# A change to a kernel

A Trainium2 kernel in raw Bass. Each change is traced through the code before it is run; then its result is given, and at the end why.

## The kernel

This version passes the check below. Parts that the changes do not touch are left out, as marked.

~~~python
from contextlib import ExitStack
import concourse.bass as bass
from concourse import mybir
F32 = mybir.dt.float32
F32R = mybir.dt.float32r
F16 = mybir.dt.float16
I32 = mybir.dt.int32
U32 = mybir.dt.uint32
ALU = mybir.AluOpType
ACT = mybir.ActivationFunctionType
AX = mybir.AxisListType
P = 128
# ... lines 13 to 15 left out
class Counter:
    def __init__(self, sem):
        self.sem, self.value = sem, 0
    def mark(self, instruction, by=1):
        instruction.then_inc(self.sem, by)
        self.value += by
        return self, self.value
class Waits:
    def __init__(self):
        self.seen = {}
    def __call__(self, engine, *marks):
        for mark in marks:
            if mark is None:
                continue
            counter, value = mark
            key = (engine.engine, counter.sem.name)
            if self.seen.get(key, 0) < value:
                engine.wait_ge(counter.sem, value)
                self.seen[key] = value
def rsqrt_step(v, wait, done, y, t, x, ready, i):
    wait(v, ready)
# ... lines 37 to 53 left out
def rsqrt_steps(nc, wait, done, y, t, x, ready):
    for i in range(RSQRT_STEPS):
        ready = rsqrt_step(nc.vector, wait, done, y, t, x, ready, i)
    return ready
def build_program(nc, x, ctx, g_xattn, g_ffn, w_q, w_k, w_v, w_router, w_gate_up, w_down,
                  w_sh_gate_up, w_sh_down, out, stage="all"):
    B, N, D = x.shape
    M = ctx.shape[1]
    HD = 16
    H = D // HD
    KD = D // P
# ... lines 65 to 68 left out
    MT = [(r, min(P, M - r)) for r in range(0, M, P)]
    NMT = len(MT)
    VW = 2 * HD + 1
    SCALE = float(HD) ** -0.5
    MULT, ADD, SUB = ALU.mult, ALU.add, ALU.subtract
    stack = ExitStack()
    with stack:
        def sb(name, shape, dt, scope=None):
            return (scope or stack).enter_context(nc.sbuf_tensor(name, shape, dt))
        def counter(name):
            return Counter(stack.enter_context(nc.semaphore(name)))
        bank = [stack.enter_context(nc.psum_tensor(f"bank{i}", [P, 512], F32)) for i in range(8)]
        wait = Waits()
        pe, act, dve, pool = (counter(n) for n in ("pe_done", "act_done", "dve_done", "pool_done"))
        PE, ACTE, DVE, POOL, SP = nc.tensor, nc.scalar, nc.vector, nc.gpsimd, nc.sync
        ident32 = sb("ident32", [P, P], F32)
        ident16 = sb("ident16", [P, P], F16)
        gates = sb("gates", [P, 2], F32)
        x_all = sb("x_all", [N, B, D], F32)
# ... lines 88 to 100 left out
        XC = B // len(x_in)
# ... lines 102 to 108 left out
        def layer_norm_stats(b0, nb, ready):
            wait(DVE, ready)
# ... lines 111 to 119 left out
        bank_free = [None] * 8
# ... lines 121 to 127 left out
        if stage == "x1":
            st = counter("stores")
            wait(SP, *x1_done)
            s = st.mark(SP.dma_start(out.rearrange("b n d -> n b d"), x_all[:]), 16)
            wait(SP, s)
# ... lines 133 to 135 left out
        nc.all_engine_barrier()
        for _ in moe:
# ... lines 138 to 156 left out
def attention(env):
    (nc, stack, sb, counter, bank, wait, pe, act, dve, pool, PE, ACTE, DVE, POOL, SP, B, N, D, M, HD,
     H, KD, HPAIR, HROW, GH, NG, MT, NMT, VW, SCALE, MULT, ADD, SUB) = (env[k] for k in (
        "nc stack sb counter bank wait pe act dve pool PE ACTE DVE POOL SP B N D M HD H KD HPAIR "
# ... lines 161 to 163 left out
    x_all, ln_mv, ln_rstd, gates, gates_loaded, load_x, XC, x1_done, ctx = (
        env[k] for k in "x_all ln_mv ln_rstd gates gates_loaded load_x XC x1_done ctx".split())
    scope = ExitStack()
    with scope:
# ... lines 168 to 172 left out
        NRAW = 5
        raw = [carve(P, [D], F32) for i in range(NRAW)]
        raw_in = [counter(f"raw_in{i}") for i in range(NRAW)]
# ... lines 176 to 203 left out
        bank_free = env["bank_free"]
        n_raw = 0
        def load_rows(src):
# ... lines 207 to 209 left out
            wait(SP, raw_free[i])
            ready = raw_in[i].mark(SP.dma_start(raw[i][0:src.shape[0], :], src), 16)
# ... lines 212 to 237 left out
        def weight_on_pe(n):
            i, ready = w_loaded[n]
            bk = w_bank[n]
            wait(PE, ready, bank_free[bk])
# ... lines 242 to 254 left out
        for _ in range(NRAW):
# ... lines 256 to 262 left out
        SLOTS = len(units)
# ... lines 264 to 266 left out
        mark = {}
# ... lines 268 to 274 left out
        def transpose_source(slot, b, t):
            side = t % 2
            rows = MT[t][1] if t < NMT else N
            def on_pe():
                if t < NMT:
                    i, ready = ctx_loaded[b, t]
                    src = raw[i][0:rows, :]
                else:
                    src, ready = xn[:], mark["xn", b]
                bk = mark["bank", b, t] = next_tr_bank()
                wait(PE, ready, bank_free[bk])
# ... lines 286 to 297 left out
            def on_act():
                psum, hi, lo = views()
                wait(ACTE, mark["T", b, t], mark.get(("src free", side)))
# ... lines 301 to 309 left out
        def project(slots, b, t, weight):
            side = t % 2
            rows = MT[t][1] if t < NMT else N
# ... lines 313 to 315 left out
            def on_pe(n):
                k, a, c = products[n]
                if n == 0:
                    mark["bank", name] = bk = next_prj_bank()
                    wait(PE, mark["src", b, t], bank_free[bk])
# ... lines 321 to 326 left out
        def take_heads(slot, b, t, weight):
            rows, dst = (MT[t][1], k_raw[0:MT[t][1], t, :]) if t < NMT else (N, q_raw[:])
# ... lines 329 to 333 left out
            def take_square():
                wait(ACTE, mark.get("square free"))
# ... lines 336 to 345 left out
        def take_values(slot, b, t):
# ... lines 347 to 351 left out
            def on_act():
                wait(ACTE, mark[name], mark.get(("values", b - 3)))
# ... lines 354 to 360 left out
        def normalise_x(slot, b):
            def on_dve():
                wait(DVE, mark["stats", b // XC], mark.get("xn free"))
# ... lines 364 to 366 left out
        def rms_factors(slots, b):
# ... lines 368 to 372 left out
            def step(i):
                engine, done = (DVE, dve) if i == 0 else (POOL, pool)
                mark["rms", b] = rsqrt_step(engine, wait, done, rms[b % 2][:], rms_tmp[:], s,
# ... lines 376 to 379 left out
        def make_pack(slot, b, t):
            if t < NMT:
                rows, src, pack, places, low_place = MT[t][1], k_raw[:, t, :], k_pack[t], (0, 2 * HD), HD
            else:
                rows, src, pack, places, low_place = N, q_raw[:], q_pack, (0, HD), 2 * HD
            n = normed[t % 2][0:rows, :]
            nh = n.rearrange("p (h d) -> p h d", d=HD)
            def scale():
                wait(DVE, mark["rms", b], mark["raw", b, t], mark.get(("normed free", t % 2)))
# ... lines 389 to 406 left out
        def transpose_pack(slot, b, t, half):
            pack, rows = (k_pack[t], P) if t < NMT else (q_pack, N)
# ... lines 409 to 412 left out
            def on_pe():
                bk = mark[name] = next_tr_bank()
                wait(PE, mark["pack", b, t], bank_free[bk])
# ... lines 416 to 420 left out
            def on_act():
                wait(ACTE, mark["pack T", b, t, half], mark.get(("scored", b - 2)))
# ... lines 423 to 437 left out
        def scores(s):
            b, g, t = unit(s)
            bk = sc_banks[s % 2]
            wait(PE, mark["kT", b], bank_free[bk])
# ... lines 442 to 447 left out
        def exp_scores(s):
            bk = sc_banks[s % 2]
            i = s // 2 % NPR
            wait(ACTE, mark["scores", s % 2], mark.get(("probs free", i)))
# ... lines 452 to 454 left out
        def split_high(s):
            i = (s - 2) // 2 % NPR
            wait(DVE, mark["probs", i], mark.get(("split free", i)))
# ... lines 458 to 461 left out
            mark["split", i] = mark["probs free", i] = dve.mark(DVE.tensor_tensor(
                probs_lo[i][:, :, :, 0:N], probs[i][:], probs_hi[i][:, :, :, 0:N], SUB))
        def weighted_values(s):
# ... lines 465 to 468 left out
            wait(PE, mark["split", i], mark["v", b], bank_free[bk])
# ... lines 470 to 478 left out
        def take_outputs(b, g, heads_free):
            bk = pv_banks[g % 2]
            wait(ACTE, mark["values", b], heads_free())
# ... lines 482 to 484 left out
        def finish_attention(slot, b):
            o = heads_out[:, :, 0:HD]
            xb = x_all[:, b, :].rearrange("p (h d) -> p h d", d=HD)
            def invert():
                wait(DVE, mark["heads", b], mark["gates"])
# ... lines 490 to 507 left out
        pj_slots = [n * SLOTS // (PJ * len(projections)) for n in range(PJ * len(projections))]
        for j in range(KD):
            at(-2 * SLOTS + T_SLOTS[0] - KD + j, "pe", weight_on_pe, early + j)
            at(-2 * SLOTS + T_SLOTS[0] - KD + j + 1, "act", weight_on_act, early + j)
            at(-2 * SLOTS + T_SLOTS[0] - KD + j + 2, "dve", weight_on_dve, early + j)
# ... lines 513 to 516 left out
        def gate_factors():
            wait(ACTE, gates_loaded)
            mark["gates"] = act.mark(ACTE.activation(gates[:], gates[:], ACT.Tanh))
        at(-SLOTS, "act", gate_factors)
        for i in range(B // XC):
            at(-2 * SLOTS + 2 + 4 * i, "pe", request_x, i)
            at(-2 * SLOTS + 10 + 7 * i, "dve", x_stats, i)
        for b in range(-2, B):
            w0 = SLOTS * b
            c, d = b + 1, b + 2
            if d < B:
# ... lines 528 to 530 left out
                for i, (t, weight) in enumerate(projections):
# ... lines 532 to 538 left out
                rms_factors([w0 + SLOTS + s for s in RMS_SLOTS], d)
            if 0 <= c < B:
# ... lines 541 to 544 left out
            if b >= 0:
# ... lines 546 to 548 left out
                finish_attention(w0 + SLOTS + PV_LAG + 1, b)
        def x1_stats(b):
            wait(DVE, x1_done[b])
            m = dve.mark(DVE.bn_stats(env["ln_stats"][:, b, :], x_all[:, b, :]))
            wait(DVE, m)
            mark["x1 mv", b] = dve.mark(DVE.bn_aggr(ln_mv[:, b, :], env["ln_stats"][:, b, :]))
        def x1_var(c):
            ch = slice(XC * c, XC * c + XC)
            wait(DVE, *[mark["x1 mv", b] for b in range(XC * c, XC * c + XC)])
            mark["x1 rstd", c] = dve.mark(DVE.tensor_scalar(
                env["ln_var"][:, ch], ln_mv[:, ch, 1], LN_EPS, None, ADD))
        def x1_rstd(c, i):
            ch = slice(XC * c, XC * c + XC)
            engine, done = (DVE, dve) if i == 0 else (POOL, pool)
            mark["x1 rstd", c] = env["rstd_ready"][c] = rsqrt_step(
                engine, wait, done, ln_rstd[:, ch], env["ln_tmp"][:, ch], env["ln_var"][:, ch],
                mark["x1 rstd", c], i)
        moe, moe_at = env["moe"], env["moe_at"]
        for b in range(B):
            at(SLOTS * (b + 1) + X1_SLOT, "dve", x1_stats, b)
        for c in range(B // XC):
            s0 = SLOTS * XC * (c + 1) + X1_SLOT + 1
# ... lines 571 to 576 left out
        def free_arena():
            next(moe)
            moe.send((mark["prj", B - 1, NMT, "q"], mark["square free"], mark["scaled", B - 1, NMT]))
        s0 = SLOTS * (B - 2) + PACK_SLOTS[NMT] + 1
        at(s0, "pe", free_arena)
        for slot in range(s0 + 1, SLOTS * B):
# ... lines 583 to 586 left out
        for s in range(min(slot for slot, _ in agenda), max(slot for slot, _ in agenda) + 1):
# ... lines 588 to 602 left out
def feed_forward(env):
    (nc, stack, sb, counter, bank, PE, ACTE, DVE, POOL, SP, B, N, D, KD, MULT, ADD, SUB) = (
        env[k] for k in "nc stack sb counter bank PE ACTE DVE POOL SP B N D KD MULT ADD SUB".split())
    wait, pe, act, dve, pool, bank_free = (env[k] for k in "wait pe act dve pool bank_free".split())
    ident32, x_all, gates, out = (env[k] for k in "ident32 x_all gates out".split())
    ln_stats, ln_mv, ln_var, ln_rstd, ln_tmp = (
        env[k] for k in "ln_stats ln_mv ln_var ln_rstd ln_tmp".split())
    rstd_ready = env["rstd_ready"]
    w_router, w_gate_up, w_down, w_sh_gate_up, w_sh_down = (
        env[k] for k in "w_router w_gate_up w_down w_sh_gate_up w_sh_down".split())
    E, F = w_down.shape[0], w_down.shape[1]
    T = B * N
    CT = 4
    NCH = B // CT
    CW = CT * N
    FQ = 256
    NQ = F // FQ
    KF = FQ // P
    SLOTS = 2 * P
    MAX_SWEEPS = -(-T // SLOTS)
# ... lines 623 to 629 stand in the diff
        def buf(name, shape, dt):
            return sb(name, shape, dt, scope)
        carve_f32r, carve = carver(env["arena_f32r"]), carver(env["arena_f32"])
        NRAW = 4
        PART = KD * FQ
        raw = [carve(P, [PART], F32) for i in range(2)]
        w_split = [[[carve_f32r(P, [PART], F32R) for _ in range(2)] for _ in range(3)]]
        xnT = [[carve_f32r(P, [KD, CW], F32R) for _ in range(2)] for _ in range(2)]
        wrT = [carve_f32r(P, [KD, P], F32R) for _ in range(2)]
        rows = [carve(P, [D], F32) for i in range(4)]
        logitsT = carve(E, [CW], F32)
        logits = carve(N, [CT, E], F32)
        top = carve(N, [CT, E], F32)
        top_index = carve(N, [CT, E], U32)
        expert = carve(N, [CT], F32)
        gate = carve(N, [CT], F32)
        gate_rstd = carve(N, [CT], F32)
        onehot = carve(N, [CT, E], F16)
        counted = carve(N, [2, E], F16)
        chunk_count = carve(N, [E], F32)
        place = carve(N, [CT, E], F32)
        slot_f = carve(N, [CT], F32)
        slot = carve(N, [B], I32)
        token_id = carve(N, [B], I32)
        columns = carve(N, [E], F32)
        list_base = carve(N, [E], F32)
        before = carve(N, [N], F16)
        ones16 = carve(N, [N], F16)
        sweep_edges = carve(1, [MAX_SWEEPS], F32)
        sweeps_f = carve(1, [2], F32)
        sweeps = carve(1, [1], I32)
        none_fill = carve(P, [E * CAP // P], I32)
        list_ids = carve(P, [E, NT], I32)
        arena_free = yield
        for engine in (SP, ACTE, DVE, POOL):
            wait(engine, *arena_free)
        m = pool.mark(POOL.iota(token_id[:], [[N, B]], base=0, channel_multiplier=1))
        m = pool.mark(POOL.iota(columns[:], [[1, E]], base=0, channel_multiplier=0,
# ... lines 668 to 674 stand in the diff
        POOL.memset(ones16[:], 1.0)
        POOL.memset(counted[:], 0.0)
        for t in rows:
            m = pool.mark(POOL.memset(t[:], 0.0))
        wait(POOL, m)
        m = pool.mark(POOL.affine_select(out=before[:], in_=ones16[:], compare_op=ALU.is_gt, fill=0.0,
                                         base=0, pattern=[[1, N]], channel_multiplier=-1))
        constants_ready = m
        lists_io = counter("lists_io")
        wait(POOL, filled)
        lists_cleared = lists_io.mark(POOL.dma_start(
            lists.rearrange("(p c) o -> p (c o)", p=P), none_fill[:]), 16)
        yield
        NUNIT = 1
        def unit_parts(gate_up, down, q):
            g = gate_up.rearrange("(k p) f -> p k f", p=P)
            d = down.rearrange("(k p) n -> p k n", p=P)
            return [g[:, :, FQ * q:FQ * q + FQ], g[:, :, F + FQ * q:F + FQ * q + FQ],
                    d[:, KF * q:KF * q + KF, :]]
        class WeightStream:
            def __init__(self, parts, raw_in, wait, act, dve):
                self.parts, self.raw_in = parts, raw_in
                self.wait, self.act, self.dve = wait, act, dve
                self.loaded, self.n_split = [], 0
                self.raw_free = [None] * NRAW
                self.unit_free = [None] * 3
                self.ready = {}
                self.load(len(raw))
            def load(self, n):
                for part in self.parts[len(self.loaded):len(self.loaded) + n]:
                    i = len(self.loaded) % NRAW
                    self.wait(SP, self.raw_free[i])
                    dst = raw[i][:].rearrange("p (a c) -> p a c", a=part.shape[1])
                    self.loaded.append(self.raw_in[i].mark(SP.dma_start(dst, part), 16))
            def split(self, n, reload=True):
                for _ in range(min(n, len(self.parts) - self.n_split)):
                    part = self.n_split
                    self.n_split += 1
                    i = part % NRAW
                    u, which = divmod(part, 3)
                    hi, lo = w_split[u % NUNIT][which]
                    self.wait(ACTE, self.loaded[part], self.unit_free[u % NUNIT])
                    high = self.act.mark(ACTE.activation(hi[:], raw[i][:], ACT.Copy))
                    self.wait(DVE, high)
                    low = self.dve.mark(DVE.tensor_tensor(lo[:], raw[i][:], hi[:].bitcast(F32), SUB))
                    self.raw_free[i] = self.ready[part] = low
# ... lines 721 to 728 stand in the diff
            nonlocal n_bank
            n_bank += 1
            return ring[n_bank % len(ring)]
        def transpose_rows(src, n_rows, dst, ready, dst_free=None):
            bk = next_bank()
            wait(PE, ready, bank_free[bk])
            for k in range(KD):
                tr = PE.transpose(bank[bk][:, P * k:P * k + n_rows], src[:, P * k:P * k + P],
                                  ident32[0:n_rows, 0:n_rows])
            transposed = pe.mark(tr)
            psum = bank[bk][:].rearrange("p (k r) -> p k r", k=KD)[:, :, 0:n_rows]
            wait(ACTE, transposed, dst_free)
            high = act.mark(ACTE.activation(dst[0], psum, ACT.Copy))
            wait(DVE, high)
            low = dve.mark(DVE.tensor_tensor(dst[1], psum, dst[0].bitcast(F32), SUB))
            bank_free[bk] = low
            return low, transposed
        router_in = counter("router_in")
        wait(SP, constants_ready)
        router_loaded = router_in.mark(SP.dma_start(rows[0][0:E, :], w_router), 16)
        wait(DVE, constants_ready)
        for t in wrT:
            m = dve.mark(DVE.tensor_copy(t[:], rows[1][:].rearrange("p (k c) -> p k c", k=KD)))
        yield
        router_ready, transposed = transpose_rows(rows[0][0:E, :], E, [t[:, :, 0:E] for t in wrT],
                                                  router_loaded, m)
        rows_free = [transposed, None, None, None]
        n_rows = 0
        wait(PE, constants_ready)
        yield
        rows_out = [counter(f"rows_out{i}") for i in range(4)]
        table_io = counter("table_io")
        xnT_ready = [None] * NCH
        xs_done = [None] * NCH
        small_free = {}
# ... lines 764 to 767 left out
        def route(c):
            b0 = CT * c
            s = slice(b0, b0 + CT)
            r, bk = [None] * CT, [None] * CT
            normal, transposed, high = [None] * CT, [None] * CT, [None] * CT
            for step in range(CT + 3):
                j = step
                if j < CT:
                    r[j] = i = next_rows()
                    wait(DVE, rstd_ready[c], rows_free[i])
                    normal[j] = dve.mark(DVE.tensor_scalar(
                        rows[i][0:N, :], x_all[:, b0 + j, :], ln_mv[:, b0 + j, 0:1],
                        ln_rstd[:, b0 + j:b0 + j + 1], SUB, MULT))
                j = step - 3
                if 0 <= j < CT:
                    psum = bank[bk[j]][:].rearrange("p (k r) -> p k r", k=KD)[:, :, 0:N]
                    hi, lo = (t[:, :, N * j:N * j + N] for t in xnT[c])
                    wait(DVE, high[j])
                    xnT_ready[c] = bank_free[bk[j]] = dve.mark(
                        DVE.tensor_tensor(lo, psum, hi.bitcast(F32), SUB))
                j = step - 2
                if 0 <= j < CT:
                    psum = bank[bk[j]][:].rearrange("p (k r) -> p k r", k=KD)[:, :, 0:N]
                    wait(ACTE, transposed[j])
                    high[j] = act.mark(ACTE.activation(xnT[c][0][:, :, N * j:N * j + N], psum, ACT.Copy))
                j = step - 1
                if 0 <= j < CT:
                    bk[j] = next_bank()
                    wait(PE, normal[j], bank_free[bk[j]])
                    for k in range(KD):
                        tr = PE.transpose(bank[bk[j]][:, P * k:P * k + N],
                                          rows[r[j]][0:N, P * k:P * k + P], ident32[0:N, 0:N])
                    transposed[j] = rows_free[r[j]] = pe.mark(tr)
                yield
            bk = next_bank()
            wait(PE, xnT_ready[c], router_ready, bank_free[bk])
            for k in range(KD):
                for n, (a, x) in enumerate(((0, 0), (0, 1), (1, 0))):
                    mm = PE.matmul(bank[bk][:, 0:CW], wrT[a][:, k, :], xnT[c][x][:, k, :],
                                   start=(k == 0 and n == 0), stop=(k == KD - 1 and n == 2))
            m = pe.mark(mm)
            wait(ACTE, m, small_free.get("logitsT"))
            bank_free[bk] = m = act.mark(ACTE.activation(logitsT[:], bank[bk][0:E, 0:CW], ACT.Copy))
            yield
            bk = next_bank()
            wait(PE, m, bank_free[bk])
            for j in range(CT):
                tr = PE.transpose(bank[bk][0:N, E * j:E * j + E], logitsT[:, N * j:N * j + N],
                                  ident32[0:E, 0:E])
            m = small_free["logitsT"] = pe.mark(tr)
            yield
            wait(DVE, m, small_free.get("rank"))
            bank_free[bk] = m = dve.mark(DVE.tensor_copy(
                logits[:], bank[bk][0:N, 0:CT * E].rearrange("n (j e) -> n j e", j=CT)))
            wait(DVE, m)
            for j in range(CT):
# ... lines 824 to 826 left out
            yield
            wait(DVE, m)
            for j in range(CT):
                m = dve.mark(DVE.max_index(top_index[:, j, :], top[:, j, :], logits[:, j, :]))
            wait(DVE, tanh)
            g = dve.mark(DVE.tensor_scalar(gate[:], gate[:], 0.5, 0.5, MULT, ADD))
# ... lines 833 to 835 left out
            g = dve.mark(DVE.tensor_tensor(gate_rstd[:], gate[:], ln_rstd[:, s], MULT))
            wait(DVE, m)
            hot = dve.mark(DVE.tensor_tensor(
                onehot[:], columns[:].unsqueeze(1).to_broadcast([N, CT, E]),
                expert[:].unsqueeze(2).to_broadcast([N, CT, E]), ALU.is_equal))
            yield
            bk = next_bank()
            wait(PE, hot, bank_free[bk])
            done = counted[:, c % 2, :]
            for j in range(CT):
                o = bank[bk][0:N, E * j:E * j + E]
                terms = [(before, onehot[:, j, :])] + [(ones16, onehot[:, i, :]) for i in range(j)]
                terms.append((ones16, done))
                for n, (a, x) in enumerate(terms):
                    mm = PE.matmul(o, a[:], x, start=(n == 0), stop=(n == len(terms) - 1))
            ranked = pe.mark(mm)
            for j in range(CT):
                i = next_rows()
                wait(DVE, g, rows_free[i])
                m = xs_done[c] = dve.mark(DVE.tensor_scalar(
                    rows[i][0:N, :], x_all[:, b0 + j, :], ln_mv[:, b0 + j, 0:1],
                    gate_rstd[:, j:j + 1], SUB, MULT))
                wait(POOL, m)
                t0 = N * (b0 + j)
                rows_free[i] = rows_out[i].mark(
                    POOL.dma_start(gated_rows[t0:t0 + N, :], rows[i][0:N, :]), 16)
                if j % 2 == 1:
                    yield
            wait(DVE, hot, small_free.get("counts"))
            m = dve.mark(DVE.tensor_reduce(chunk_count[:], onehot[:].rearrange("n j e -> n e j"), AX.X, ADD))
            wait(DVE, ranked)
            bank_free[bk] = m2 = dve.mark(DVE.tensor_tensor(
                place[:], bank[bk][0:N, 0:CT * E].rearrange("n (j e) -> n j e", j=CT),
                list_base[:].unsqueeze(1).to_broadcast([N, CT, E]), ADD))
            wait(DVE, m)
            small_free["counts"] = dve.mark(
                DVE.tensor_tensor(counted[:, (c + 1) % 2, :], chunk_count[:], done, ADD))
            wait(DVE, m2)
            m = small_free["rank"] = dve.mark(DVE.tensor_tensor(place[:], place[:], onehot[:], MULT))
            yield
            wait(DVE, m)
            m = dve.mark(DVE.tensor_reduce(slot_f[:], place[:], AX.X, ADD))
            wait(DVE, m)
            m = dve.mark(DVE.tensor_copy(slot[:, s], slot_f[:]))
            wait(POOL, m, lists_cleared)
            for b in range(b0, b0 + CT):
                small_free["table"] = table_io.mark(POOL.indirect_dma_start(
                    lists, bass.IndirectOffsetOnAxis(ap=slot[:, b:b + 1], axis=0),
                    token_id[:, b:b + 1], None), 16)
            wait(PE, small_free["counts"])
# ... lines 886 to 892 stand in the diff
        NUNIT = 3
        raw += [buf(f"w_raw{i}", [P, PART], F32) for i in range(len(raw), NRAW)]
        xnT += [[buf(f"xnT_{p}{c}", [P, KD, CW], F32R) for p in ("hi", "lo")] for c in range(len(xnT), NCH)]
        w_split += [[[buf(f"w{n}{s}_{p}", [P, PART], F32R) for p in ("hi", "lo")] for n in ("gate", "up", "down")]
                    for s in range(1, NUNIT)]
        hT = [[buf("hT_hi0", [P, KF, CW], F32R), buf("hT_lo0", [P, KF, CW], F32R)],
# ... lines 899 to 904 stand in the diff
                banks = []
                for which in range(2):
                    bk = next_bank()
                    banks.append(bk)
                    wait(PE, w_ready[which], x_ready, bank_free[bk])
                    w = [t[:].rearrange("p (k f) -> p k f", k=KD) for t in wu[which]]
                    for k in range(KD):
                        for i, (a, x) in enumerate(((0, 0), (0, 1), (1, 0))):
                            mm = PE.matmul(bank[bk][:, 0:width], w[a][:, k, P * j:P * j + P], xs[x][:, k, :],
                                           start=(k == 0 and i == 0), stop=(k == KD - 1 and i == 2))
                    m = pe.mark(mm)
                    between()
                    h = hidden[j % 2][:, 0:width]
                    if which == 0:
                        wait(ACTE, m, hidden_free[j % 2])
                        m = bank_free[bk] = act.mark(ACTE.activation(h, bank[bk][:, 0:width], ACT.Silu))
                        wait(DVE, m)
                    else:
                        wait(DVE, m)
                        m = bank_free[bk] = dve.mark(DVE.tensor_tensor(h, bank[bk][:, 0:width], h, MULT))
                wait(ACTE, m, hT_free[n % 2])
                high = act.mark(ACTE.activation(hi[:, j, :], h, ACT.Copy))
                wait(DVE, high)
                hidden_free[j % 2] = low = dve.mark(DVE.tensor_tensor(
                    lo[:, j, :], h, hi[:, j, :].bitcast(F32), SUB))
            return low
        hidden_free = [None] * 2
        hT_free = [None] * 2
        def down_product(n, wd, r0, n_r, bk, w_ready, h_ready, first, last):
            hi, lo = hT[n % 2]
            wait(PE, w_ready, h_ready, bank_free[bk])
            w = [t[:].rearrange("p (k n) -> p k n", k=KF) for t in wd]
            for j in range(KF):
                for i, (h, a) in enumerate(((hi, 0), (hi, 1), (lo, 0))):
                    mm = PE.matmul(bank[bk][0:n_r, :], h[:, j, r0:r0 + n_r], w[a][:, j, :],
# ... lines 940 to 957 stand in the diff
                x2_done[b] = bank_free[bk] = dve.mark(DVE.scalar_tensor_tensor(
                    out=x_all[:, b, :], in0=bank[bk][0:N, :], scalar=gates[0:N, 1:2],
# ... lines 960 to 1091 stand in the diff
def kernel(**inputs):
    import numpy as np
    import concourse.bacc as bacc
    from concourse.bass_utils import run_bass_kernel_spmd
    nc = bacc.Bacc("TRN2", target_bir_lowering=False, num_devices=1)
    arrays, args = {}, []
    for name in _INS:
        arrays[name] = np.ascontiguousarray(inputs[name])
        args.append(nc.dram_tensor(name, arrays[name].shape, mybir.dt.from_np(arrays[name].dtype),
                                   kind="ExternalInput").ap())
    out = nc.dram_tensor("out", arrays["x"].shape, F32, kind="ExternalOutput").ap()
    build_program(nc, *args, out)
    result = run_bass_kernel_spmd(nc, [arrays], core_ids=[0])
    return result.results[0]["out"]
~~~

## The check

Each version is built for the chip and then run in the instruction-level simulator with its race detector on. The run must end, and the outputs must be finite and agree with the reference within bounds. A version can fail by a data race, a semaphore race, a deadlock, NaN or inf, wrong values, a read of memory that it has not written, or a refusal by the build. The simulator fills memory that was never written with NaN and refuses most reads of bytes that still belong to an earlier tile. The race detector takes semaphore waits and drains, with what follows from them, as order. Queue order serves between TensorE's matmuls and transposes, except in the row-tile case below; on another engine it does not order a compute instruction's write after an earlier compute instruction's read, whatever the distance. It also counts as data races, when nothing orders them, two engines on one PSUM bank and 32-partition quadrant, reads included; two matmuls from different row tiles of one tiling mode into one bank and quadrant; and two Pool instructions in which different Q7 cores both read or both write the same 16 partitions, the cores being counted from each operand's start partition. A wait on an engine's compute instruction covers its earlier compute instructions. Most reads of SBUF or PSUM bytes last written under another tensor's name are refused, padding included.

## Change 1, to the kernel above

~~~diff
--- before.py
+++ after.py
@@ -623,7 +623,8 @@
     CAP = MAX_SWEEPS * SLOTS
     NT = SLOTS // P
     gated_rows = nc.dram_tensor("gated_rows", (T, D), F32).ap()
-    routed_rows = nc.dram_tensor("routed_rows", (T, D), F32).ap()
+    x2_rows = nc.dram_tensor("x2_rows", (T, D), F32).ap()
+    out_rows = out.rearrange("b n d -> (b n) d")
     lists = nc.dram_tensor("expert_lists", (E * CAP, 1), I32).ap()
     scope = ExitStack()
     with scope:
@@ -668,7 +669,7 @@
                                 allow_small_or_imprecise_dtypes=True))
         m = pool.mark(POOL.iota(list_base[:], [[CAP, E]], base=0, channel_multiplier=0,
                                 allow_small_or_imprecise_dtypes=True))
-        m = pool.mark(POOL.iota(sweep_edges[:], [[SLOTS, MAX_SWEEPS]], base=0, channel_multiplier=0,
+        m = pool.mark(POOL.iota(sweep_edges[:], [[SLOTS, MAX_SWEEPS]], base=SLOTS, channel_multiplier=0,
                                 allow_small_or_imprecise_dtypes=True))
         m = pool.mark(POOL.iota(none_fill[:], [[0, E * CAP // P]], base=T, channel_multiplier=0))
         filled = m
@@ -721,8 +722,9 @@
                     if reload:
                         self.load(1)
         raw_in = [counter(f"w_raw_in{i}") for i in range(NRAW)]
-        shared_w = WeightStream([p for q in range(NQ) for p in unit_parts(w_sh_gate_up, w_sh_down, q)],
-                                raw_in, wait, act, dve)
+        expert_parts = [p for e in range(E) for q in range(NQ) for p in unit_parts(w_gate_up[e], w_down[e], q)]
+        stream = WeightStream([p for q in range(NQ) for p in unit_parts(w_sh_gate_up, w_sh_down, q)]
+                              + expert_parts, raw_in, wait, act, dve)
         n_bank = 0
         ring = (2, 3)
         def next_bank():
@@ -886,7 +888,7 @@
             yield
         yield from route(0)
         for _ in range(len(raw)):
-            shared_w.split(1, reload=False)
+            stream.split(1, reload=False)
             yield
         yield "attention over"
         ring = (0, 1, 2, 3)
@@ -899,6 +901,8 @@
               [buf("hT_hi1", [P, KF, CW], F32R), carve_f32r(P, [KF, CW], F32R)]]
         hidden = [carve(P, [CW], F32), buf("hidden1", [P, CW], F32)]
         y_rows = [buf(f"y_rows{i}", [P, D], F32) for i in range(NT)]
+        for t in y_rows:
+            y_cleared = pool.mark(POOL.memset(t[:], 0.0))
         def gate_up_product(n, wu, xs, width, w_ready, x_ready):
             hi, lo = (t[:, :, 0:width] for t in hT[n % 2])
             for j in range(KF):
@@ -940,18 +944,19 @@
                                    start=(first and j == 0 and i == 0),
                                    stop=(last and j == KF - 1 and i == 2))
             return pe.mark(mm)
-        shared_w.load(NRAW)
+        stream.load(NRAW)
         routes = (step for c in range(1, NCH) for step in route(c))
         def beside_shared():
             next(routes, None)
             next(routes, None)
         between = beside_shared
         x2_done = [None] * B
+        x2_out = counter("x2_out")
         def shared_down(n, q, c, h_ready):
             for j in range(CT):
                 b = CT * c + j
                 bk = 4 + (CT * n + j) % 4
-                m = down_product(n, w_split[q % NUNIT][2], N * j, N, bk, shared_w.ready[3 * q + 2],
+                m = down_product(n, w_split[q % NUNIT][2], N * j, N, bk, stream.ready[3 * q + 2],
                                  h_ready, True, True)
                 between()
                 wait(DVE, m, xs_done[c], x2_done[b])
@@ -960,132 +965,153 @@
                     in1=x_all[:, b, :], op0=MULT, op1=ADD))
             hT_free[n % 2] = m
             if c == NCH - 1:
-                shared_w.unit_free[q % NUNIT] = m
-        pending = None
+                stream.unit_free[q % NUNIT] = m
+            if q == NQ - 1:
+                wait(ACTE, x2_done[CT * c + CT - 1])
+                small_free["x2"] = x2_out.mark(ACTE.dma_start(
+                    x2_rows[CW * c:CW * c + CW, :].rearrange("(b n) d -> n b d", n=N),
+                    x_all[:, CT * c:CT * c + CT, :]), 16)
+        class Sweep:
+            def __init__(self, index, stream, first_unit, sems, rows_free, xsT_free, ids_wait, x2_wait):
+                self.stream, self.u0, self.x2_wait = stream, first_unit, x2_wait
+                ids_io, *self.y_io = sems[:1 + 2 * NT]
+                self.rows_in = sems[1 + 2 * NT:]
+                self.rows_free, self.xsT_free, self.y_free = rows_free, xsT_free, [None] * NT
+                self.gathered, self.x_ready, self.residual = {}, {}, [None] * NT
+                by_sweep = lists.rearrange("(e s p i) o -> p e s (i o)", e=E, s=MAX_SWEEPS, i=NT)
+                wait(ACTE, ids_wait)
+                self.ids_ready = ids_io.mark(ACTE.dma_start(
+                    list_ids[:], by_sweep[:, :, index, :].rearrange("p e s i -> p (e s) i")), 16)
+            def gather(self, e):
+                wait(POOL, self.ids_ready)
+                for i in range(NT):
+                    r = (NT * e + i) % 4
+                    wait(POOL, self.rows_free[r])
+                    self.gathered[e, i] = self.rows_in[r].mark(POOL.indirect_dma_start(
+                        rows[r][:], None, gated_rows,
+                        bass.IndirectOffsetOnAxis(ap=list_ids[:, e, i:i + 1], axis=0),
+                        bounds_check=T - 1, oob_is_err=False), 16)
+            def transpose_expert(self, e):
+                for i in range(NT):
+                    r = (NT * e + i) % 4
+                    self.x_ready[e], self.rows_free[r] = transpose_rows(
+                        rows[r][:], P, [t[:, :, P * i:P * i + P] for t in xnT[e % 2]],
+                        self.gathered[e, i], self.xsT_free[e % 2])
+            def gather_residual(self, e):
+                wait(POOL, self.x2_wait, y_cleared)
+                for i in range(NT):
+                    wait(POOL, self.y_free[i])
+                    self.residual[i] = self.y_io[i].mark(POOL.indirect_dma_start(
+                        y_rows[i][:], None, x2_rows,
+                        bass.IndirectOffsetOnAxis(ap=list_ids[:, e, i:i + 1], axis=0),
+                        bounds_check=T - 1, oob_is_err=False), 16)
+            def down(self, n, e, q, h_ready):
+                u = self.u0 + n
+                for i in range(NT):
+                    bk = 4 + NT * (e % 2) + i
+                    m = down_product(n, w_split[u % NUNIT][2], P * i, P, bk, self.stream.ready[3 * u + 2],
+                                     h_ready, q == 0, q == NQ - 1)
+                    between()
+                    if q == NQ - 1:
+                        wait(DVE, m, self.residual[i])
+                        bank_free[bk] = added = dve.mark(DVE.scalar_tensor_tensor(
+                            out=y_rows[i][:], in0=bank[bk][:], scalar=gates[:, 1:2],
+                            in1=y_rows[i][:], op0=MULT, op1=ADD))
+                        wait(POOL, added)
+                        self.y_free[i] = self.y_io[NT + i].mark(POOL.indirect_dma_start(
+                            out_rows, bass.IndirectOffsetOnAxis(ap=list_ids[:, e, i:i + 1], axis=0),
+                            y_rows[i][:], None, bounds_check=T - 1, oob_is_err=False), 16)
+                hT_free[n % 2] = self.stream.unit_free[u % NUNIT] = m
+            def run(self, down_before):
+                for n, (e, q) in enumerate((e, q) for e in range(E) for q in range(NQ)):
+                    if q == 0 and e + 1 < E:
+                        self.gather(e + 1)
+                    if q == 1:
+                        self.gather_residual(e)
+                    if q == NQ - 1 and e + 1 < E:
+                        self.transpose_expert(e + 1)
+                    u = self.u0 + n
+                    h_ready = gate_up_product(
+                        n, w_split[u % NUNIT], [t[:, :, 0:SLOTS] for t in xnT[e % 2]], SLOTS,
+                        [self.stream.ready[3 * u], self.stream.ready[3 * u + 1]], self.x_ready[e])
+                    if q == NQ - 1:
+                        self.xsT_free[e % 2] = (pe, pe.value)
+                    if down_before:
+                        down_before()
+                    down_before = lambda n=n, e=e, q=q, h=h_ready: self.down(n, e, q, h)
+                down_before()
+        def splits(stream):
+            while True:
+                stream.split(1)
+                yield
+                yield
+        def sweep_semaphores(name):
+            return ([counter(f"{name}_{n}") for n in ["ids"] + [f"residual{i}" for i in range(NT)]
+                     + [f"y_out{i}" for i in range(NT)]] + [counter(f"{name}_rows{i}") for i in range(4)])
+        down_before = None
+        xnT_free = {}
         for n, (q, c) in enumerate((q, c) for q in range(NQ) for c in range(NCH)):
             h_ready = gate_up_product(n, w_split[q % NUNIT], [t[:] for t in xnT[c]], CW,
-                                      [shared_w.ready[3 * q], shared_w.ready[3 * q + 1]], xnT_ready[c])
-            if pending:
-                shared_down(*pending)
-            pending = (n, q, c, h_ready)
+                                      [stream.ready[3 * q], stream.ready[3 * q + 1]], xnT_ready[c])
+            xnT_free[c] = (pe, pe.value)
+            if down_before:
+                down_before()
+            down_before = lambda n=n, q=q, c=c, h=h_ready: shared_down(n, q, c, h)
             if c > 0 or q == 0:
-                shared_w.split(1)
-        shared_down(*pending)
+                stream.split(1)
+            if (q, c) == (NQ - 1, 1):
+                first = Sweep(slice(0, 1), stream, NQ, sweep_semaphores("first"), rows_free,
+                              [xnT_free[0], xnT_free[1]], small_free["table"], None)
+                first.gather(0)
+        first.transpose_expert(0)
         bk = next_bank()
         wait(PE, small_free["counts"], bank_free[bk])
         m = pe.mark(PE.matmul(bank[bk][0:N, 0:E], ones16[:], counted[:, NCH % 2, :], start=True, stop=True))
         wait(DVE, m)
-        m = dve.mark(DVE.tensor_reduce(sweeps_f[:, 0:1], bank[bk][0:1, 0:E], AX.X, ALU.max))
+        bank_free[bk] = m = dve.mark(DVE.tensor_reduce(sweeps_f[:, 0:1], bank[bk][0:1, 0:E], AX.X, ALU.max))
         wait(DVE, m)
         m = dve.mark(DVE.tensor_scalar(sweep_edges[:], sweep_edges[:], sweeps_f[:, 0:1], None, ALU.is_lt))
         wait(DVE, m)
         m = dve.mark(DVE.tensor_reduce(sweeps_f[:, 1:2], sweep_edges[:], AX.X, ADD))
         wait(DVE, m)
         sweeps_ready = dve.mark(DVE.tensor_copy(sweeps[:], sweeps_f[:, 1:2]))
+        between = splits(stream).__next__
+        def last_shared():
+            shared_last()
+            first.x2_wait = small_free["x2"]
+        shared_last = down_before
+        first.run(last_shared)
         for e in (PE, ACTE, DVE, POOL, SP):
             wait(e, sweeps_ready)
-        wait(POOL, small_free["table"], *rows_free, *x2_done)
-        wait(SP, small_free["table"])
-        n_sweeps = nc.values_load(sweeps[0:1, 0:1], min_val=1, max_val=MAX_SWEEPS)
-        loop_sems = ([counter(f"sweep_{n}") for n in "pe act dve ids y_rows0 y_rows1".split()]
-                     + [counter(f"sweep_rows{i}") for i in range(4)]
-                     + [counter(f"sweep_raw{i}") for i in range(NRAW)])
-        nc.all_engine_barrier()
-        with nc.Fori(0, n_sweeps) as sweep:
-            wait = Waits()
-            pe, act, dve, ids_io, *y_out = loop_sems[:6]
-            rows_in, raw_in = loop_sems[6:10], loop_sems[10:]
-            bank_free = [None] * 8
-            hidden_free, hT_free = [None] * 2, [None] * 2
-            y_free = [None] * NT
-            stream = WeightStream([p for e in range(E) for q in range(NQ)
-                                   for p in unit_parts(w_gate_up[e], w_down[e], q)],
-                                  raw_in, wait, act, dve)
-            by_sweep = lists.rearrange("(e s p i) o -> p e s (i o)", e=E, s=MAX_SWEEPS, i=NT)
-            ids_ready = ids_io.mark(ACTE.dma_start(
-                list_ids[:], by_sweep[:, :, bass.ds(sweep, 1), :].rearrange("p e s i -> p (e s) i")), 16)
-            gathered, xsT_free, x_ready = {}, [None] * 2, {}
-            rows_free = [None] * 4
-            def gather(e):
-                wait(POOL, ids_ready)
-                for i in range(NT):
-                    r = (NT * e + i) % 4
-                    wait(POOL, rows_free[r])
-                    gathered[e, i] = rows_in[r].mark(POOL.indirect_dma_start(
-                        rows[r][:], None, gated_rows,
-                        bass.IndirectOffsetOnAxis(ap=list_ids[:, e, i:i + 1], axis=0),
-                        bounds_check=T - 1, oob_is_err=False), 16)
-            def transpose_expert(e):
-                for i in range(NT):
-                    r = (NT * e + i) % 4
-                    x_ready[e], rows_free[r] = transpose_rows(
-                        rows[r][:], P, [t[:, :, P * i:P * i + P] for t in xnT[e % 2]], gathered[e, i],
-                        xsT_free[e % 2])
-            def expert_down(n, e, q, h_ready):
-                for i in range(NT):
-                    bk = 4 + NT * (e % 2) + i
-                    m = down_product(n, w_split[n % NUNIT][2], P * i, P, bk, stream.ready[3 * n + 2],
-                                     h_ready, q == 0, q == NQ - 1)
-                    between()
-                    if q == NQ - 1:
-                        wait(ACTE, m, y_free[i])
-                        bank_free[bk] = copied = act.mark(ACTE.activation(y_rows[i][:], bank[bk][:], ACT.Copy))
-                        wait(POOL, copied)
-                        y_free[i] = y_out[i].mark(POOL.indirect_dma_start(
-                            routed_rows, bass.IndirectOffsetOnAxis(ap=list_ids[:, e, i:i + 1], axis=0),
-                            y_rows[i][:], None, bounds_check=T - 1, oob_is_err=False), 16)
-                hT_free[n % 2] = stream.unit_free[n % NUNIT] = m
-            def splits():
-                while True:
-                    stream.split(1)
-                    yield
-                    yield
-            gather(0)
-            stream.split(3)
-            transpose_expert(0)
-            between = splits().__next__
-            pending = None
-            for n, (e, q) in enumerate((e, q) for e in range(E) for q in range(NQ)):
-                if q == 0 and e + 1 < E:
-                    gather(e + 1)
-                if q == NQ - 1 and e + 1 < E:
-                    transpose_expert(e + 1)
-                h_ready = gate_up_product(
-                    n, w_split[n % NUNIT], [t[:, :, 0:SLOTS] for t in xnT[e % 2]], SLOTS,
-                    [stream.ready[3 * n], stream.ready[3 * n + 1]], x_ready[e])
-                if q == NQ - 1:
-                    xsT_free[e % 2] = (pe, pe.value)
-                if pending:
-                    expert_down(*pending)
-                pending = (n, e, q, h_ready)
-            expert_down(*pending)
-            wait(POOL, *y_free, *[gathered[E - 2 + i // NT, i % NT] for i in range(2 * NT)])
-            wait(SP, *y_free)
+        wait(POOL, *first.y_free)
+        wait(SP, *first.y_free)
+        further = nc.values_load(sweeps[0:1, 0:1], min_val=0, max_val=MAX_SWEEPS - 1)
+        loop_sems = [counter(f"loop_{n}") for n in ("pe", "act", "dve")]
+        loop_sweep = sweep_semaphores("loop")
+        loop_raw = [counter(f"loop_raw{i}") for i in range(NRAW)]
+        with nc.If(further):
             nc.all_engine_barrier()
-            POOL.dma_reset()
-            for c in loop_sems:
-                POOL.sem_clear(c.sem)
-            nc.all_engine_barrier()
-        wait = Waits()
-        done = counter("final_done")
-        final_in = [counter(f"final_in{i}") for i in range(NRAW)]
-        stores = counter("stores")
-        PB = 2
-        free = [None] * NRAW
-        routed_b = routed_rows.rearrange("(b n) d -> n b d", n=N)
-        out_b = out.rearrange("b n d -> n b d")
-        for n in range(B // PB):
-            i, s = n % NRAW, slice(PB * n, PB * n + PB)
-            dst = raw[i][0:N, :].rearrange("n (b d) -> n b d", b=PB)
-            wait(SP, free[i])
-            loaded = final_in[i].mark(SP.dma_start(dst, routed_b[:, s, :]), 16)
-            wait(DVE, loaded)
-            free[i] = m = done.mark(DVE.scalar_tensor_tensor(
-                out=x_all[:, s, :], in0=dst, scalar=gates[0:N, 1:2], in1=x_all[:, s, :],
-                op0=MULT, op1=ADD))
-            wait(ACTE, m)
-            stored = stores.mark(ACTE.dma_start(out_b[:, s, :], x_all[:, s, :]), 16)
-        wait(ACTE, stored)
+            with nc.Fori(0, further) as sweep:
+                wait = Waits()
+                pe, act, dve = loop_sems
+                y_cleared = None
+                bank_free = [None] * 8
+                hidden_free, hT_free = [None] * 2, [None] * 2
+                loop_stream = WeightStream(expert_parts, loop_raw, wait, act, dve)
+                again = Sweep(bass.ds(sweep + 1, 1), loop_stream, 0, loop_sweep, [None] * 4,
+                              [None] * 2, None, None)
+                again.gather(0)
+                loop_stream.split(3)
+                again.transpose_expert(0)
+                between = splits(loop_stream).__next__
+                again.run(None)
+                wait(POOL, *again.y_free, *again.gathered.values())
+                wait(SP, *again.y_free)
+                nc.all_engine_barrier()
+                POOL.dma_reset()
+                for c in loop_sems + loop_sweep + loop_raw:
+                    POOL.sem_clear(c.sem)
+                nc.all_engine_barrier()
 _INS = ["x", "ctx_2048", "g_xattn", "g_ffn", "L0_xattn_Wq", "L0_xattn_Wk", "L0_xattn_Wv",
         "L0_ffn_router_w", "L0_ffn_w_gate_up", "L0_ffn_w_down", "L0_ffn_shared_gate_up",
         "L0_ffn_shared_down"]
~~~

### Trace

1. The hunks, in order.
- H1: DRAM `routed_rows` goes. DRAM `x2_rows` and the view `out_rows` arrive.
- H2: `sweep_edges` iota gets `base=SLOTS`.
- H3: one `stream` carries shared parts, then expert parts, over `raw`, `w_split` and the `w_raw_in` semaphores.
- H4: the early `split` uses `stream`.
- H5: Pool memsets `y_rows` and sets `y_cleared`.
- H6: `stream.load(NRAW)`; new counter `x2_out`.
- H7: `shared_down` stores each chunk of `x_all` to `x2_rows` from ACT in the last q. Class `Sweep` holds gather, transpose, residual gather, down, scatter. Sweep 0 is straight-line and its `gather(0)` is issued inside the shared loop. Later sweeps sit in `nc.If` plus `Fori`. The wait `wait(POOL, small_free["table"], *rows_free, *x2_done)`, a barrier and the final add loop are removed.

2. Sizes. placeholder The split schedule (2 early, NCH for q=0, NCH-1 for each later q) feeds 3 parts per unit exactly when NCH=4. So B=16. KD=4, KF=2, NT=2. F is not printed; NQ=2 is used below.

3. H2. Edges become 256, 512, 768 and so on, and `is_lt` the largest count gives 0 to `MAX_SWEEPS - 1` further sweeps. `max_val=MAX_SWEEPS - 1` matches that, and the loop reads list section `sweep + 1`, at most `MAX_SWEEPS - 1`. The sections stay inside `lists`.

4. H3, the weight ring. Are the parts ready in time? Parts 0 and 1 are split early, n=0..3 split 2..5, n=4 none, n=5..7 split 6, 7, 8. Unit 2 is expert 0, q=0, with `u0`=NQ=2: ready. In `run`, n=0 makes four `between` calls (parts 9, 10); `last_shared` makes four more (11, 12).
Part 12 belongs to unit 4, slot 1, and `unit_free[1]` is still None there, since `shared_down` sets it only after its loop. Does part 12 overwrite bytes still read? It is the gate part. Its last readers are the PE matmuls of shared n=7, and ACT has since waited on those through `wait(ACTE, m, hidden_free[j % 2])`. Part 14, the down part, is split in run n=1, after `unit_free[1]` is set. Part 15 (unit 5, gate) falls in `down(0)`; its old readers finished in run n=0, again waited by ACT and DVE. Parts 16 and 17 come after `unit_free[2]` is set. Closed. Raw slots are closed by `self.wait(SP, self.raw_free[i])`.

5. H5 and the residual. `y_rows` is a new allocation, and the memset writes all 128 partitions under that name after the barrier that precedes `for _ in moe`. `gather_residual` waits `y_cleared`, then `self.y_free[i]`. Entries with id T are skipped and leave finite old bytes. For e=1 it runs at (1, q=1), after (1, q=0) has called `down` of (0, q=1), which sets `y_free`. DVE waits `self.residual[i]`; Pool waits `added` before the scatter. Closed.

6. `x2_rows`. The store follows `wait(ACTE, x2_done[CT * c + CT - 1])`; a wait on that DVE instruction covers the earlier ones. The four stores share `x2_out`, but only the full value 64 is waited, so no partial count matters. `first.x2_wait` is set in `last_shared`, during n=0; the first residual gather is at n=1. Closed. `out_rows` gets one write per token across experts and sweeps.

7. xnT reuse. `[xnT_free[0], xnT_free[1]]` are PE marks after the last shared reads of chunks 0 and 1. `transpose_rows` makes ACT wait on them before writing `dst[0]`, and DVE follows `high`. The last shared products read xnT[2] and xnT[3]. Banks 4 to 7 are guarded by `bank_free[bk]` in `down_product`; the moved count matmul also updates `bank_free[bk]`.

8. `gated_rows`, the DRAM source of `gather`. Who writes it? `route` does: `rows_free[i] = rows_out[i].mark(POOL.dma_start(gated_rows[t0:t0 + N, :], ...))`, with four semaphores, one per rows buffer. Each chunk calls `next_rows` four times for normalising and four times for the gated rows. The body of `next_rows` is left out, but rows 0..3 rotating puts the last four writes (batches 12 to 15) on all four semaphores. No later `route` step reuses those buffers, so no DVE wait covers them.
The routes end well before n=5: two steps per `between`, about sixteen steps per chunk, so about 24 calls.

9. Does `first.gather(0)` wait for all four? It is issued at (q, c)=(1, 1). It waits `self.ids_ready`, then for i=0, r=0: `wait(POOL, self.rows_free[0])`, then issues. For i=1 it adds only `rows_free[1]`. The final values of `rows_out[2]` and `rows_out[3]` are first waited in `gather(1)`. Yet `gather(0)` picks tokens of any batch, and each index column holds alternate slots of expert 0's list, so late batches belong to it.

10. Is there another order? `ids_ready` follows `wait(ACTE, ids_wait)`, which is `small_free["table"]`. The table DMAs were issued on Pool after the row writes, and wait only for `m` (DVE) and `lists_cleared`. The Trainium skill's DMA page says that DMAs on the same queue or engine are not ordered for a later read of an earlier write, and that the first DMA's completion semaphore must be waited. The table's completion is therefore no completion of `rows_out[2]` or `[3]`. The removed `wait(POOL, small_free["table"], *rows_free, *x2_done)` supplied exactly this, and no line replaces it. The suspicion stands.

11. Remaining places. In the loop, `gather(0)` follows a barrier and complete waits, so this hole does not recur. `sems[:1 + 2 * NT]` yields 5 and leaves 4 for rows. `wait(POOL, *first.y_free)` waits cumulative values on both scatter semaphores. Clears follow a barrier. Pool's waits form no cycle, since each, those of `gather(e + 1)` included, waits only on marks made earlier in the code.

12. Weighing. Values should be right in practice, because the row writes are issued long before the first gather. The one fault is an unordered DRAM pair: the last `gated_rows` writes on two semaphores against the two gathers of `gather(0)`. It is absent by order on every schedule, whatever the timing. The doubt is how the detector records an indirect gather's DRAM reads. The forecast is a data race on `gated_rows`.

Verdict before the run: it fails with a data race (chance of passing: 42 in 100).

### Result

The version passed the check.

## Why change 1 passed

A near version produced NaN or inf:

~~~text
NonfiniteError: y_rows0 has 10240 nan elements, 15.625%
~~~

From that version to this one:

~~~diff
--- before.py
+++ after.py
@@ -902,4 +902,6 @@
         hidden = [carve(P, [CW], F32), buf("hidden1", [P, CW], F32)]
         y_rows = [buf(f"y_rows{i}", [P, D], F32) for i in range(NT)]
+        for t in y_rows:
+            y_cleared = pool.mark(POOL.memset(t[:], 0.0))
         def gate_up_product(n, wu, xs, width, w_ready, x_ready):
             hi, lo = (t[:, :, 0:width] for t in hT[n % 2])
@@ -997,5 +999,5 @@
                         self.gathered[e, i], self.xsT_free[e % 2])
             def gather_residual(self, e):
-                wait(POOL, self.x2_wait)
+                wait(POOL, self.x2_wait, y_cleared)
                 for i in range(NT):
                     wait(POOL, self.y_free[i])
@@ -1093,4 +1095,5 @@
                 wait = Waits()
                 pe, act, dve = loop_sems
+                y_cleared = None
                 bank_free = [None] * 8
                 hidden_free, hT_free = [None] * 2, [None] * 2
~~~

The easiest place to break was the bounds-checked residual gather. Lists are prefilled with T by `none_fill`, and `bounds_check=T - 1, oob_is_err=False` makes the gather skip those entries. Their partitions of `y_rows` then receive nothing, yet `in1=y_rows[i][:]` reads all 128 partitions.

`y_cleared = pool.mark(POOL.memset(t[:], 0.0))` writes every byte under that name first, and `wait(POOL, self.x2_wait, y_cleared)` puts the gather after the memset. Later skipped rows hold finite old values, and their scatter is skipped too.

The near version lacks both the memset and the wait. It reported `y_rows0 has 10240 nan elements, 15.625%`: with D=512 (KD=4), that is 20 whole rows of 128, likely 20 unfilled list places. The kernel before the change needed no clear, since an ACT copy from a full bank wrote all of `y_rows` before each scatter. The deciding rule, that the simulator fills memory that was never written with NaN, comes from the check; the message shows that fill in the skipped rows.

The `gated_rows` reads are ordered through `wait(ACTE, ids_wait)`, with `ids_wait` being `small_free["table"]`, and then `wait(POOL, self.ids_ready)`. The table DMAs follow the row writes on the Pool queue. The Trainium skill's DMA page says that in SWDGE all 16 engines post a strongly ordered increment, which lands after each engine's earlier writes. The full count therefore covers those row writes.

On a chip. No chip run of this version is shown, and a pass in the simulator leaves that open.

The trace in hindsight. The forecast was wrong. Step 10 failed: "The table's completion is therefore no completion of `rows_out[2]` or `[3]`". It used the rule that two DMAs on one queue are unordered, which concerns a dependent DMA issued without a completion wait. Here there is a wait, on the full count of a later SWDGE DMA. The same page's account of strongly ordered increments, posted by all 16 engines whatever the shape, closes the pair. An HWDGE DMA on fewer engines would not give this.

The printed chain was enough: `POOL.dma_start(gated_rows[...])`, then the table `POOL.indirect_dma_start`, `wait(ACTE, ids_wait)`, `self.ids_ready`, `gather(0)`.

Step 9's "first waited in `gather(1)`" is true only of direct waits. Step 12's "absent by order on every schedule" falls with step 10; the passing version does not have that fault. Step 5 did close the real initialisation risk correctly.

To carry over. When a change drops direct waits on Pool-issued DMA writes, check whether the reader waits for the full count of a later Pool-issued DMA, whose strongly ordered increments on all 16 engines cover the earlier writes. When a bounds-checked gather becomes the only filler of a tile that is read whole, check that the tile was written before.
